# A change to a kernel

A Trainium2 kernel in raw Bass. Each change is traced through the code before it is run; then its result is given, and at the end why.

## The kernel

This version passes the check below.

~~~python
import concourse.bass as bass
from concourse import mybir
from contextlib import ExitStack
P = 128
EPS = 1e-8
F32 = mybir.dt.float32
ACT = mybir.ActivationFunctionType
ALU = mybir.AluOpType
def build(nc, xT_in, condT_in, Wx, Wh, bT, bC, w, outT):
    D, B, SEQ = xT_in.shape
    K = D // P
    G = 4
    Q = P // G
    I_, F_, O_, G_ = range(G)
    PAIR = 2
    TURNED = (I_, G_)
    STILL = (F_, O_)
    T = 4
    ROWS = T * B
    NBODY = SEQ // T
    CELL = 8
    AT_I, AT_F, AT_G, AT_HALF, AT_C = 0, 1, 2, 4, 5
    WARM = 32
    AT_X = 256
    NOUT = 512
    NCH = SEQ // NOUT
    ctx = ExitStack()
    with ctx:
        def sb(name, shape):
            return ctx.enter_context(nc.sbuf_tensor(name, shape, F32))
        def sem(name):
            return ctx.enter_context(nc.semaphore(name))
        wx_sb = sb("wx_sb", [P, K, G * D])
        wh_sb = sb("wh_sb", [P, K, G * D])
        bias_sb = sb("bias_sb", [P, PAIR * D])
        bias_col = sb("bias_col", [P, PAIR * K])
        picks = sb("picks", [P, Q])
        xh = sb("xh", [P, K, B, SEQ + 2 * T])
        xp = sb("xp", [P, K, ROWS])
        hst = sb("hst", [P, K, T * ROWS])
        gates = sb("gates", [P, K, B, CELL])
        junk = sb("junk", [P, K, B, G])
        ogate = sb("ogate", [P, K, B])
        zeros = sb("zeros", [P, P])
        tanhc = sb("tanhc", [P, K, B])
        warmed = sb("warmed", [P, 1])
        condT = sb("condT", [P, K, B])
        ysq = sb("ysq", [P, K, B])
        yscale = sb("yscale", [P, K, B])
        w_sb = sb("w_sb", [P, K, D])
        wsq = sb("wsq", [P, K, D])
        demod = sb("demod", [P, K, B])
        wmod = sb("wmod", [P, B, K, D])
        ores = sb("ores", [P, 2, NOUT])
        pA = [ctx.enter_context(nc.psum_tensor(f"pA{j}", [P, 512], F32)) for j in range(K)]
        pB = ctx.enter_context(nc.psum_tensor("pB", [P, K, PAIR, 512], F32))
        pS = ctx.enter_context(nc.psum_tensor("pS", [P, K, 512], F32))
        pT = [pB[:, j, 0, :] for j in range(K)]
        sums = [pB[:, j, 1, :] for j in range(K)] + [pS[:, j, :] for j in range(K)]
        pD, pX, pO = pS[:, 0, :], pT[0][:, AT_X:AT_X + PAIR * K * ROWS], pA
        x_begun, x_loaded, cond_loaded, w_loaded, wx_loaded, wh_loaded, bias_loaded = (sem(n) for n in (
            "x_begun", "x_loaded", "cond_loaded", "w_loaded", "wx_loaded", "wh_loaded", "bias_loaded"))
        out_written = [sem(f"out_written{n}") for n in range(2)]
        bias_zeroed, buffers_zeroed, operands_ready = (sem(n) for n in (
            "bias_zeroed", "buffers_zeroed", "operands_ready"))
        ys_ready, squares_ready, demod_summed, demod_added, demod_rooted, demod_ready, wmod_ready = (sem(n) for n in (
            "ys_ready", "squares_ready", "demod_summed", "demod_added", "demod_rooted", "demod_ready", "wmod_ready"))
        picks_zeroed, xp_ready, x_summed, zeros_ready, filled, xh_ready, layer_summed, result_ready = (sem(n) for n in (
            "picks_zeroed", "xp_ready", "x_summed", "zeros_ready", "filled", "xh_ready", "layer_summed", "result_ready"))
        sums_ready = [sem(f"sums_ready{j}") for j in range(K)]
        osum_ready = [sem(f"osum_ready{j}") for j in range(K)]
        turned_and_fsum_ready = [sem(f"turned_and_fsum_ready{j}") for j in range(K)]
        gates_ready = [sem(f"gates_ready{j}") for j in range(K)]
        x_edged = sem("x_edged")
        x_carried = [sem(f"x_carried{n}") for n in range(PAIR)]
        cell_ready = [sem(f"cell_ready{j}") for j in range(K)]
        tanh_ready = [sem(f"tanh_ready{j}") for j in range(K)]
        h_ready = [sem(f"h_ready{j}") for j in range(K)]
        block = ctx.enter_context(nc.Block())
        XCUT = [0, 64, 384, 704, SEQ]
        UNITS = [(b, ch, o) for ch in range(NCH) for b in range(B) for o in range(K)]
        def two(of, c, j, step):
            return of.rearrange("p (g d) -> p g d", d=D)[:, ::step, j * P + c * Q:j * P + (c + 1) * Q]
        def tile(of, c, j, g):
            lo = g * D + j * P + c * Q
            return of[:, lo:lo + Q]
        def h_slot(t):
            return (ROWS + B) * t
        @block.sync
        def _(sp):
            sp.dma_start(wx_sb[:, :, :], Wx.rearrange("(k p) g -> p k g", p=P)).then_inc(wx_loaded, 16)
            for k in range(K):
                sp.dma_start(xh[:, k, :, 1:1 + XCUT[1]], xT_in[k * P:(k + 1) * P, :, 0:XCUT[1]]).then_inc(x_begun, 16)
            sp.wait_ge(h_ready[0], 2 * T)
            for lo, hi in zip(XCUT[1:], XCUT[2:]):
                for k in range(K):
                    sp.dma_start(xh[:, k, :, 1 + lo:1 + hi], xT_in[k * P:(k + 1) * P, :, lo:hi]).then_inc(x_loaded, 16)
            sp.dma_start(w_sb[:, :, :], w.rearrange("(k p) o -> p k o", p=P)).then_inc(w_loaded, 16)
            for n, (b, ch, o) in enumerate(UNITS):
                sp.wait_ge(result_ready, n + 1)
                sp.dma_start(outT[o * P:(o + 1) * P, b, ch * NOUT:(ch + 1) * NOUT], ores[:, n % 2, :]).then_inc(out_written[n % 2], 16)
            for n in range(2):
                sp.wait_ge(out_written[n], 16 * (len(UNITS) // 2))
        @block.gpsimd
        def _(pool):
            pool.memset(bias_sb[:, :], 0.0).then_inc(bias_zeroed, 1)
            pool.memset(xh[:, :, :, 0:1], 0.0).then_inc(x_edged, 1)
            pool.memset(xh[:, :, :, 1 + SEQ:SEQ + 2 * T], 0.0).then_inc(xh_ready, T)
            def spread(t):
                pool.tensor_copy(xp[:, :, :].rearrange("p k (t b) -> p k b t", b=B), xh[:, :, :, t]).then_inc(xp_ready, 1)
            pool.wait_ge(x_edged, 1)
            pool.wait_ge(x_begun, 16 * K)
            spread(slice(0, T))
            pool.wait_ge(filled, 1)
            spread(slice(T, 2 * T))
            def bodies(lo, hi, aside=None):
                with pool.Fori(lo, hi) as it:
                    for s in range(T):
                        for j in range(K):
                            pool.wait_ge(h_ready[j], it * T + (s + 2))
                        at = h_slot((s + 2) % T)
                        now = xh[:, :, :, bass.ds(it * T + (s + 1), 1)]
                        pool.tensor_tensor(now, now, hst[:, :, at:at + B].unsqueeze(3), ALU.add).then_inc(xh_ready, 1)
                    pool.wait_ge(filled, it + 2)
                    spread(bass.ds(it * T + 2 * T, T))
                    if aside is not None:
                        aside()
            def squares(k):
                pool.tensor_tensor(wsq[:, k, :], w_sb[:, k, :], w_sb[:, k, :], ALU.mult).then_inc(squares_ready, 1)
            def modulated(b, k):
                pool.tensor_tensor(wmod[:, b, k, :], w_sb[:, k, :], yscale[:, k, b:b + 1].broadcast_to([P, D]),
                                   ALU.mult).then_inc(wmod_ready, 1)
            EARLY = XCUT[1] // T - 3
            bodies(0, EARLY)
            pool.wait_ge(x_loaded, 16 * K * (len(XCUT) - 2))
            pool.wait_ge(w_loaded, 16)
            pool.wait_ge(ys_ready, 1)
            for k in range(K):
                bodies(EARLY + k, EARLY + k + 1, lambda: squares(k))
            for n in range(B * K):
                bodies(EARLY + K + n, EARLY + K + n + 1, lambda: modulated(n // K, n % K))
            bodies(EARLY + K + B * K, NBODY)
        @block.scalar
        def _(act):
            act.dma_start(wh_sb[:, :, :], Wh.rearrange("(k p) g -> p k g", p=P)).then_inc(wh_loaded, 16)
            act.dma_start(condT[:, :, :], condT_in.rearrange("p (k b) -> p k b", k=K)).then_inc(cond_loaded, 16)
            act.wait_ge(bias_zeroed, 1)
            for n, g in enumerate(TURNED):
                act.dma_start(bias_sb[0:1, n * D:(n + 1) * D], bT[:, g * D:(g + 1) * D]).then_inc(bias_loaded, 16)
            act.dma_start(bias_col[:, :], bC[:, F_ * K:(O_ + 1) * K]).then_inc(bias_loaded, 16)
            act.wait_ge(zeros_ready, 1)
            act.activation(warmed[:, :], zeros[:, 0:1], ACT.Sigmoid)
            with act.Fori(0, NBODY) as it:
                for s in range(T):
                    t = (s + 1) % T
                    cols = slice(B * t, B * (t + 1))
                    for j in range(K):
                        act.wait_ge(turned_and_fsum_ready[j], it * (2 * T) + 2 * (s + 1))
                        act.activation(gates[:, j, :, 0:2 * PAIR].rearrange("p b (q a) -> p a q b", a=PAIR),
                                       pB[:, j, :, 0:PAIR * Q].rearrange("p a (q r) -> p a q r", q=PAIR)[:, :, :, cols],
                                       ACT.Sigmoid).then_inc(gates_ready[j], 1)
                    for j in range(K):
                        act.wait_ge(osum_ready[j], it * T + (s + 1))
                        act.activation(ogate[:, j, :], sums[K + j][:, cols], ACT.Sigmoid)
                        act.wait_ge(cell_ready[j], it * T + (s + 1))
                        act.activation(tanhc[:, j, :], gates[:, j, :, AT_C], ACT.Tanh, scale=2.0).then_inc(tanh_ready[j], 1)
            act.wait_ge(demod_added, 1)
            act.activation(demod[:, :, :], demod[:, :, :], ACT.Sqrt).then_inc(demod_rooted, 1)
        @block.tensor
        def _(pe):
            def fill_bias(j):
                for c in range(G):
                    last = pe.matmul(pA[j][c * Q:(c + 1) * Q, 0:PAIR * Q].rearrange("p (g u) -> p g u", u=Q), picks[:, :],
                                     two(bias_sb[:, :], c, j, 1), start=True, stop=False, skip_group_check=True)
                return last
            def fill_x(j, k):
                for c in range(G):
                    last = pe.matmul(pA[j][c * Q:c * Q + ROWS, 0:PAIR * Q].rearrange("p (g u) -> p g u", u=Q), xp[:, k, :],
                                     two(wx_sb[:, k, :], c, j, G_), start=False, stop=False, skip_group_check=True)
                return last
            def sum_x(n, k):
                for c in range(G):
                    last = pe.matmul(pX[c * Q:(c + 1) * Q, n * ROWS:(n + 1) * ROWS], tile(wx_sb[:, k, :], c, n % K, STILL[n // K]),
                                     xp[:, k, :], start=(k == 0), stop=(k == K - 1), skip_group_check=True)
                return last
            XSUMS = [(n, k) for n in range(PAIR * K) for k in range(K)]
            def turned(t, j, k):
                lo, M = ROWS * t, B * (t + 1)
                for c in range(G):
                    last = pe.matmul(pA[j][c * Q:c * Q + M, 0:PAIR * Q].rearrange("p (g u) -> p g u", u=Q), hst[:, k, lo:lo + M],
                                     two(wh_sb[:, k, :], c, j, G_), start=False, stop=True, skip_group_check=True)
                return last
            def turned_one(t, j, k, n):
                lo, M = ROWS * t, B * (t + 1)
                for c in range(G):
                    last = pe.matmul(pA[j][c * Q:c * Q + M, n * Q:(n + 1) * Q], hst[:, k, lo:lo + M],
                                     tile(wh_sb[:, k, :], c, j, TURNED[n]), start=False, stop=True, skip_group_check=True)
                return last
            def still(t, g, j, k, cs=range(G)):
                n = STILL.index(g) * K + j
                for c in cs:
                    last = pe.matmul(sums[n][c * Q:(c + 1) * Q, B * t:B * (t + 1)], tile(wh_sb[:, k, :], c, j, g),
                                     hst[:, k, h_slot(t):h_slot(t) + B], start=False, stop=True, skip_group_check=True)
                return last
            def filler(start):
                pe.matmul(pA[0][0:Q, P:2 * P], picks[:, :], zeros[:, :], start=start, stop=True, skip_group_check=True)
            pe.wait_ge(zeros_ready, 1)
            pe.wait_ge(operands_ready, 1)
            for n in range(PAIR * K):
                for c in range(G):
                    pe.matmul(sums[n][c * Q:(c + 1) * Q, 0:PAIR * Q], picks[:, :], zeros[:, 0:PAIR * Q], start=True, stop=True)
            for _ in range(WARM):
                filler(True)
            pe.wait_ge(operands_ready, 3)
            for j in range(K):
                fill_bias(j)
            pe.wait_ge(xp_ready, 1)
            for n, k in XSUMS:
                last = sum_x(n, k)
            last.then_inc(x_summed, 1)
            for j in range(K):
                for k in range(K):
                    last = fill_x(j, k)
            last.then_inc(filled, 1)
            pe.wait_ge(operands_ready, 4)
            for n in range(PAIR):
                pe.wait_ge(x_carried[n], 1)
            with pe.Fori(0, NBODY) as it:
                for s in range(T):
                    t = (s + 1) % T
                    pe.wait_ge(h_ready[0], it * T + (s + 1))
                    turned(t, 0, 0)
                    turned_one(t, 1, 0, 0)
                    pe.wait_ge(h_ready[1], it * T + (s + 1))
                    turned(t, 0, 1).then_inc(sums_ready[0], 1)
                    turned_one(t, 1, 0, 1)
                    turned(t, 1, 1).then_inc(sums_ready[1], 1)
                    if t == 0:
                        pe.wait_ge(x_carried[0], it + 2)
                    for j in range(K):
                        still(t, F_, j, 0)
                        still(t, F_, j, 1).then_inc(turned_and_fsum_ready[j], 1)
                    if t == 0:
                        pe.wait_ge(x_carried[1], it + 2)
                    for j in range(K):
                        still(t, O_, j, 0)
                        still(t, O_, j, 1).then_inc(osum_ready[j], 1)
                    if s < PAIR:
                        if s == 0:
                            pe.wait_ge(xp_ready, it + 2)
                        pe.wait_ge(gates_ready[0], it * T + (s + 1))
                        for n, k in XSUMS[s * len(XSUMS) // PAIR:(s + 1) * len(XSUMS) // PAIR]:
                            last = sum_x(n, k)
                        if s == PAIR - 1:
                            last.then_inc(x_summed, 1)
                    elif t == T - 1:
                        pe.wait_ge(gates_ready[1], it * T + (s + 1))
                        for j in range(K):
                            fill_bias(j)
                        for j in range(K):
                            for k in range(K):
                                last = fill_x(j, k)
                        last.then_inc(filled, 1)
                    else:
                        pe.wait_ge(xh_ready, it * T + (2 * T - 1))
                        pe.wait_ge(gates_ready[0], it * T + (s + 1))
                        filler(False)
            pe.wait_ge(squares_ready, K)
            pe.wait_ge(x_carried[1], NBODY + 1)
            pe.wait_ge(h_ready[0], SEQ + 1)
            for o in range(K):
                for k in range(K):
                    last = pe.matmul(pD[:, o * B:(o + 1) * B], wsq[:, k, o * P:(o + 1) * P], ysq[:, k, :],
                                     start=(k == 0), stop=(k == K - 1))
            last.then_inc(demod_summed, 1)
            pe.wait_ge(wmod_ready, B * K)
            pe.wait_ge(xh_ready, T + SEQ)
            for n, (b, ch, o) in enumerate(UNITS):
                if n >= 2:
                    pe.wait_ge(result_ready, n - 1)
                for k in range(K):
                    last = pe.matmul(pO[n % 2][:, :], wmod[:, b, k, o * P:(o + 1) * P],
                                     xh[:, k, b, 1 + ch * NOUT:1 + (ch + 1) * NOUT], start=(k == 0), stop=(k == K - 1))
                last.then_inc(layer_summed, 1)
        @block.vector
        def _(dve):
            dve.memset(picks[:, :], 0.0).then_inc(picks_zeroed, 1)
            dve.memset(zeros[:, :], 0.0).then_inc(zeros_ready, 1)
            dve.wait_ge(picks_zeroed, 1)
            dve.memset(picks[0:1, 0:ROWS], 1.0).then_inc(operands_ready, 1)
            dve.memset(gates[:, :, :, :], 0.0).then_inc(buffers_zeroed, 1)
            dve.memset(hst[:, :, :], 0.0).then_inc(buffers_zeroed, 1)
            dve.wait_ge(buffers_zeroed, 2)
            dve.memset(gates[:, :, :, AT_HALF:AT_HALF + 1], -0.5)
            dve.wait_ge(cond_loaded, 16)
            dve.tensor_scalar(yscale[:, :, :], condT[:, :, :], 1.0 / D ** 0.5, None, ALU.mult).then_inc(ys_ready, 1)
            dve.wait_ge(ys_ready, 1)
            dve.tensor_tensor(ysq[:, :, :], yscale[:, :, :], yscale[:, :, :], ALU.mult)
            g_cols = slice(G_ * D, (G_ + 1) * D)
            dve.wait_ge(bias_loaded, 16 * 3)
            dve.tensor_scalar(bias_sb[0:1, D:PAIR * D], bias_sb[0:1, D:PAIR * D], 2.0, None, ALU.mult).then_inc(operands_ready, 1)
            dve.wait_ge(wx_loaded, 16)
            dve.tensor_scalar(wx_sb[:, :, g_cols], wx_sb[:, :, g_cols], 2.0, None, ALU.mult).then_inc(operands_ready, 1)
            dve.wait_ge(wh_loaded, 16)
            dve.tensor_scalar(wh_sb[:, :, g_cols], wh_sb[:, :, g_cols], 2.0, None, ALU.mult).then_inc(operands_ready, 1)
            for j in range(K):
                dve.tensor_copy(hst[:, j, h_slot(1):h_slot(1) + B], condT[:, j, :]).then_inc(h_ready[j], 1)
            def carry_x(n):
                at = n * K * ROWS
                into = pS if n else pB[:, :, 1, :]
                dve.tensor_tensor(into[:, :, 0:ROWS], pX[:, at:at + K * ROWS].rearrange("p (j r) -> p j r", r=ROWS),
                                  bias_col[:, n * K:(n + 1) * K].unsqueeze(2).broadcast_to([P, K, ROWS]),
                                  ALU.add).then_inc(x_carried[n], 1)
            dve.wait_ge(x_summed, 1)
            for n in range(PAIR):
                carry_x(n)
            with dve.Fori(0, NBODY) as it:
                for s in range(T):
                    t = (s + 1) % T
                    for j in range(K):
                        dve.wait_ge(sums_ready[j], it * T + (s + 1))
                        dve.transpose(pT[j][:, 0:PAIR * Q], pA[j][:, 0:PAIR * Q]).then_inc(turned_and_fsum_ready[j], 1)
                    for j in range(K):
                        dve.wait_ge(gates_ready[j], it * T + (s + 1))
                        for b in range(B):
                            cell = dve.tensor_tensor_reduce(
                                out=junk[:, j, b, :], in0=gates[:, j, b, AT_I:AT_F + 1].unsqueeze(2).broadcast_to([P, 2, 2]),
                                in1=gates[:, j, b, AT_G:AT_G + 6].rearrange("p (a c) -> p a c", a=2)[:, :, ::2],
                                scale=1.0, scalar=0.0, op0=ALU.mult, op1=ALU.add,
                                accum_out=gates[:, j, b, AT_C:AT_C + 1])
                        cell.then_inc(cell_ready[j], 1)
                    if t == T - 1:
                        dve.wait_ge(x_summed, it + 2)
                        carry_x(0)
                    at = h_slot((t + 1) % T)
                    for j in range(K):
                        dve.wait_ge(tanh_ready[j], it * T + (s + 1))
                        dve.tensor_tensor(hst[:, j, at:at + B], tanhc[:, j, :], ogate[:, j, :], ALU.mult).then_inc(h_ready[j], 1)
                    if t == T - 1:
                        carry_x(1)
            dve.wait_ge(demod_summed, 1)
            dve.tensor_scalar(demod[:, :, :], pD[:, 0:K * B].rearrange("p (o b) -> p o b", o=K), EPS, None,
                              ALU.add).then_inc(demod_added, 1)
            dve.wait_ge(demod_rooted, 1)
            dve.reciprocal(demod[:, :, :], demod[:, :, :]).then_inc(demod_ready, 1)
            dve.wait_ge(demod_ready, 1)
            for n, (b, ch, o) in enumerate(UNITS):
                dve.wait_ge(layer_summed, n + 1)
                if n >= 2:
                    dve.wait_ge(out_written[n % 2], 16 * (n // 2))
                dve.scalar_tensor_tensor(out=ores[:, n % 2, :], in0=pO[n % 2][:, :], scalar=demod[:, o, b:b + 1],
                                         in1=xh[:, o, b, 1 + ch * NOUT:1 + (ch + 1) * NOUT], op0=ALU.mult,
                                         op1=ALU.add).then_inc(result_ready, 1)
def kernel(**inputs):
    import numpy as _np
    import concourse.bacc as _bacc
    from concourse import mybir as _mybir
    from concourse.bass_utils import run_bass_kernel_spmd as _run
    x = _np.asarray(inputs["x"])
    b, seq, d = x.shape
    laid = {
        "xT": _np.ascontiguousarray(x.transpose(2, 0, 1)),
        "condT": _np.ascontiguousarray(_np.asarray(inputs["cond_1024"]).T.reshape(d // 128, 128, b).transpose(1, 0, 2).reshape(128, -1)),
        "Wx": _np.ascontiguousarray(inputs["L0_cond_Wx"]),
        "Wh": _np.ascontiguousarray(inputs["L0_cond_Wh"]),
        "bT": _np.ascontiguousarray(_np.asarray(inputs["L0_cond_b"]).reshape(1, 4 * d)),
        "bC": _np.ascontiguousarray(_np.asarray(inputs["L0_cond_b"]).reshape(4 * d // 128, 128).T),
        "w": _np.ascontiguousarray(inputs["L1_cond_weight"]),
    }
    nc = _bacc.Bacc("TRN2", target_bir_lowering=False, num_devices=1)
    arrays, args = {}, []
    for name, a in laid.items():
        arrays[f"in_{name}_dram"] = a
        args.append(nc.dram_tensor(f"in_{name}_dram", a.shape, _mybir.dt.from_np(a.dtype), kind="ExternalInput").ap())
    args.append(nc.dram_tensor("outT_dram", (d, b, seq), _mybir.dt.float32, kind="ExternalOutput").ap())
    build(nc, *args)
    r = _run(nc, [arrays], core_ids=[0])
    return _np.ascontiguousarray(r.results[0]["outT_dram"].transpose(1, 2, 0))
~~~

## The check

Each version is built for the chip and then run in the instruction-level simulator with its race detector on. The run must end, and the outputs must be finite and agree with the reference within bounds. A version can fail by a data race, a semaphore race, a deadlock, NaN or inf, wrong values, a read of memory that it has not written, or a refusal by the build. The simulator fills memory that was never written with NaN and refuses most reads of bytes that still belong to an earlier tile.

## Change 1, to the kernel above

~~~diff
--- before.py
+++ after.py
@@ -6,7 +6,7 @@
 F32 = mybir.dt.float32
 ACT = mybir.ActivationFunctionType
 ALU = mybir.AluOpType
-def build(nc, xT_in, condT_in, Wx, Wh, bT, bC, w, outT):
+def build(nc, xT_in, condT_in, Wx, Wh, bR, bC, w, outT):
     D, B, SEQ = xT_in.shape
     K = D // P
     G = 4
@@ -21,6 +21,7 @@
     CELL = 8
     AT_I, AT_F, AT_G, AT_HALF, AT_C = 0, 1, 2, 4, 5
     WARM = 32
+    FILL = (1, 1, 1, 2)
     AT_X = 256
     NOUT = 512
     NCH = SEQ // NOUT
@@ -32,7 +33,7 @@
             return ctx.enter_context(nc.semaphore(name))
         wx_sb = sb("wx_sb", [P, K, G * D])
         wh_sb = sb("wh_sb", [P, K, G * D])
-        bias_sb = sb("bias_sb", [P, PAIR * D])
+        bias_rows = sb("bias_rows", [P, K, PAIR * Q])
         bias_col = sb("bias_col", [P, PAIR * K])
         picks = sb("picks", [P, Q])
         xh = sb("xh", [P, K, B, SEQ + 2 * T])
@@ -61,8 +62,7 @@
         x_begun, x_loaded, cond_loaded, w_loaded, wx_loaded, wh_loaded, bias_loaded = (sem(n) for n in (
             "x_begun", "x_loaded", "cond_loaded", "w_loaded", "wx_loaded", "wh_loaded", "bias_loaded"))
         out_written = [sem(f"out_written{n}") for n in range(2)]
-        bias_zeroed, buffers_zeroed, operands_ready = (sem(n) for n in (
-            "bias_zeroed", "buffers_zeroed", "operands_ready"))
+        buffers_zeroed, operands_ready = (sem(n) for n in ("buffers_zeroed", "operands_ready"))
         ys_ready, squares_ready, demod_summed, demod_added, demod_rooted, demod_ready, wmod_ready = (sem(n) for n in (
             "ys_ready", "squares_ready", "demod_summed", "demod_added", "demod_rooted", "demod_ready", "wmod_ready"))
         picks_zeroed, xp_ready, x_summed, zeros_ready, filled, xh_ready, layer_summed, result_ready = (sem(n) for n in (
@@ -71,7 +71,8 @@
         osum_ready = [sem(f"osum_ready{j}") for j in range(K)]
         turned_and_fsum_ready = [sem(f"turned_and_fsum_ready{j}") for j in range(K)]
         gates_ready = [sem(f"gates_ready{j}") for j in range(K)]
-        x_edged = sem("x_edged")
+        x_edged, rows_doubled, rows_cleared = (sem(n) for n in ("x_edged", "rows_doubled", "rows_cleared"))
+        rows_reset = [sem(f"rows_reset{j}") for j in range(K)]
         x_carried = [sem(f"x_carried{n}") for n in range(PAIR)]
         cell_ready = [sem(f"cell_ready{j}") for j in range(K)]
         tanh_ready = [sem(f"tanh_ready{j}") for j in range(K)]
@@ -103,7 +104,6 @@
                 sp.wait_ge(out_written[n], 16 * (len(UNITS) // 2))
         @block.gpsimd
         def _(pool):
-            pool.memset(bias_sb[:, :], 0.0).then_inc(bias_zeroed, 1)
             pool.memset(xh[:, :, :, 0:1], 0.0).then_inc(x_edged, 1)
             pool.memset(xh[:, :, :, 1 + SEQ:SEQ + 2 * T], 0.0).then_inc(xh_ready, T)
             def spread(t):
@@ -144,9 +144,7 @@
         def _(act):
             act.dma_start(wh_sb[:, :, :], Wh.rearrange("(k p) g -> p k g", p=P)).then_inc(wh_loaded, 16)
             act.dma_start(condT[:, :, :], condT_in.rearrange("p (k b) -> p k b", k=K)).then_inc(cond_loaded, 16)
-            act.wait_ge(bias_zeroed, 1)
-            for n, g in enumerate(TURNED):
-                act.dma_start(bias_sb[0:1, n * D:(n + 1) * D], bT[:, g * D:(g + 1) * D]).then_inc(bias_loaded, 16)
+            act.dma_start(bias_rows[:, :, :], bR).then_inc(bias_loaded, 16)
             act.dma_start(bias_col[:, :], bC[:, F_ * K:(O_ + 1) * K]).then_inc(bias_loaded, 16)
             act.wait_ge(zeros_ready, 1)
             act.activation(warmed[:, :], zeros[:, 0:1], ACT.Sigmoid)
@@ -159,6 +157,8 @@
                         act.activation(gates[:, j, :, 0:2 * PAIR].rearrange("p b (q a) -> p a q b", a=PAIR),
                                        pB[:, j, :, 0:PAIR * Q].rearrange("p a (q r) -> p a q r", q=PAIR)[:, :, :, cols],
                                        ACT.Sigmoid).then_inc(gates_ready[j], 1)
+                    if t == T - 1:
+                        act.activation(pA[1][:, 0:PAIR * Q], bias_rows[:, 1, :], ACT.Copy).then_inc(rows_reset[1], 1)
                     for j in range(K):
                         act.wait_ge(osum_ready[j], it * T + (s + 1))
                         act.activation(ogate[:, j, :], sums[K + j][:, cols], ACT.Sigmoid)
@@ -168,11 +168,6 @@
             act.activation(demod[:, :, :], demod[:, :, :], ACT.Sqrt).then_inc(demod_rooted, 1)
         @block.tensor
         def _(pe):
-            def fill_bias(j):
-                for c in range(G):
-                    last = pe.matmul(pA[j][c * Q:(c + 1) * Q, 0:PAIR * Q].rearrange("p (g u) -> p g u", u=Q), picks[:, :],
-                                     two(bias_sb[:, :], c, j, 1), start=True, stop=False, skip_group_check=True)
-                return last
             def fill_x(j, k):
                 for c in range(G):
                     last = pe.matmul(pA[j][c * Q:c * Q + ROWS, 0:PAIR * Q].rearrange("p (g u) -> p g u", u=Q), xp[:, k, :],
@@ -202,27 +197,32 @@
                     last = pe.matmul(sums[n][c * Q:(c + 1) * Q, B * t:B * (t + 1)], tile(wh_sb[:, k, :], c, j, g),
                                      hst[:, k, h_slot(t):h_slot(t) + B], start=False, stop=True, skip_group_check=True)
                 return last
-            def filler(start):
-                pe.matmul(pA[0][0:Q, P:2 * P], picks[:, :], zeros[:, :], start=start, stop=True, skip_group_check=True)
+            def clear(of):
+                for c in range(G):
+                    pe.matmul(of[c * Q:(c + 1) * Q, 0:PAIR * Q], picks[:, :], zeros[:, 0:PAIR * Q], start=True, stop=True)
+            def filler(count):
+                for _ in range(count):
+                    pe.matmul(pA[0][0:Q, P:2 * P], picks[:, :], zeros[:, :], start=False, stop=True, skip_group_check=True)
             pe.wait_ge(zeros_ready, 1)
             pe.wait_ge(operands_ready, 1)
             for n in range(PAIR * K):
-                for c in range(G):
-                    pe.matmul(sums[n][c * Q:(c + 1) * Q, 0:PAIR * Q], picks[:, :], zeros[:, 0:PAIR * Q], start=True, stop=True)
-            for _ in range(WARM):
-                filler(True)
-            pe.wait_ge(operands_ready, 3)
+                clear(sums[n])
             for j in range(K):
-                fill_bias(j)
+                last = clear(pA[j])
+            filler(WARM)
+            pe.matmul(pA[K - 1][0:Q, P:2 * P], picks[:, :], zeros[:, :], start=False, stop=True,
+                      skip_group_check=True).then_inc(rows_cleared, 1)
+            pe.wait_ge(operands_ready, 2)
             pe.wait_ge(xp_ready, 1)
             for n, k in XSUMS:
                 last = sum_x(n, k)
             last.then_inc(x_summed, 1)
             for j in range(K):
+                pe.wait_ge(rows_reset[j], 1)
                 for k in range(K):
                     last = fill_x(j, k)
             last.then_inc(filled, 1)
-            pe.wait_ge(operands_ready, 4)
+            pe.wait_ge(operands_ready, 3)
             for n in range(PAIR):
                 pe.wait_ge(x_carried[n], 1)
             with pe.Fori(0, NBODY) as it:
@@ -253,18 +253,18 @@
                             last = sum_x(n, k)
                         if s == PAIR - 1:
                             last.then_inc(x_summed, 1)
+                        filler(FILL[s])
                     elif t == T - 1:
-                        pe.wait_ge(gates_ready[1], it * T + (s + 1))
                         for j in range(K):
-                            fill_bias(j)
-                        for j in range(K):
+                            pe.wait_ge(rows_reset[j], it + 2)
                             for k in range(K):
                                 last = fill_x(j, k)
                         last.then_inc(filled, 1)
+                        filler(FILL[s])
                     else:
                         pe.wait_ge(xh_ready, it * T + (2 * T - 1))
                         pe.wait_ge(gates_ready[0], it * T + (s + 1))
-                        filler(False)
+                        filler(FILL[s])
             pe.wait_ge(squares_ready, K)
             pe.wait_ge(x_carried[1], NBODY + 1)
             pe.wait_ge(h_ready[0], SEQ + 1)
@@ -297,8 +297,14 @@
             dve.wait_ge(ys_ready, 1)
             dve.tensor_tensor(ysq[:, :, :], yscale[:, :, :], yscale[:, :, :], ALU.mult)
             g_cols = slice(G_ * D, (G_ + 1) * D)
-            dve.wait_ge(bias_loaded, 16 * 3)
-            dve.tensor_scalar(bias_sb[0:1, D:PAIR * D], bias_sb[0:1, D:PAIR * D], 2.0, None, ALU.mult).then_inc(operands_ready, 1)
+            def reset_rows(j):
+                return dve.tensor_copy(pA[j][:, 0:PAIR * Q], bias_rows[:, j, :])
+            dve.wait_ge(bias_loaded, 16 * 2)
+            dve.tensor_scalar(bias_rows[:, :, Q:PAIR * Q], bias_rows[:, :, Q:PAIR * Q], 2.0, None, ALU.mult).then_inc(rows_doubled, 1)
+            dve.wait_ge(rows_doubled, 1)
+            dve.wait_ge(rows_cleared, 1)
+            for j in range(K):
+                reset_rows(j).then_inc(rows_reset[j], 1)
             dve.wait_ge(wx_loaded, 16)
             dve.tensor_scalar(wx_sb[:, :, g_cols], wx_sb[:, :, g_cols], 2.0, None, ALU.mult).then_inc(operands_ready, 1)
             dve.wait_ge(wh_loaded, 16)
@@ -320,6 +326,9 @@
                     for j in range(K):
                         dve.wait_ge(sums_ready[j], it * T + (s + 1))
                         dve.transpose(pT[j][:, 0:PAIR * Q], pA[j][:, 0:PAIR * Q]).then_inc(turned_and_fsum_ready[j], 1)
+                    if t == T - 1:
+                        dve.wait_ge(turned_and_fsum_ready[0], it * (2 * T) + 2 * (s + 1))
+                        reset_rows(0).then_inc(rows_reset[0], 1)
                     for j in range(K):
                         dve.wait_ge(gates_ready[j], it * T + (s + 1))
                         for b in range(B):
@@ -363,7 +372,7 @@
         "condT": _np.ascontiguousarray(_np.asarray(inputs["cond_1024"]).T.reshape(d // 128, 128, b).transpose(1, 0, 2).reshape(128, -1)),
         "Wx": _np.ascontiguousarray(inputs["L0_cond_Wx"]),
         "Wh": _np.ascontiguousarray(inputs["L0_cond_Wh"]),
-        "bT": _np.ascontiguousarray(_np.asarray(inputs["L0_cond_b"]).reshape(1, 4 * d)),
+        "bR": _np.ascontiguousarray(_np.repeat(_np.asarray(inputs["L0_cond_b"]).reshape(4, d // 128, 4, 32)[0::3].transpose(2, 1, 0, 3), 32, axis=0).reshape(128, d // 128, 64)),
         "bC": _np.ascontiguousarray(_np.asarray(inputs["L0_cond_b"]).reshape(4 * d // 128, 128).T),
         "w": _np.ascontiguousarray(inputs["L1_cond_weight"]),
     }
~~~

### Trace

**Step 1. Diff, in order.**
- `bT` becomes `bR` in the `build` signature. `FILL = (1, 1, 1, 2)` is new.
- `bias_sb [P, PAIR*D]` becomes `bias_rows [P, K, PAIR*Q]`.
- Semaphore `bias_zeroed` goes. `rows_doubled`, `rows_cleared` and `rows_reset[j]` arrive.
- gpsimd loses the bias memset.
- scalar: one `bias_rows` DMA replaces two. At `t == T - 1` a Copy writes `pA[1][:, 0:64]`.
- tensor: `fill_bias` goes. `clear` covers `pA[j]`, `filler` takes a count and never starts a group, and `rows_cleared` is signalled. `operands_ready` thresholds become 1, 2, 3. `fill_x` waits on `rows_reset[j]`, the `gates_ready[1]` wait goes, and fillers follow every step.
- vector: doubles `bias_rows`, resets both banks in the prologue, and resets `pA[0]` each body at `t == T - 1`.
- host: the `bR` array.

**Step 2. Sizes.** Banks are K + 2K + K = 4K, which is 8 for K = 2, so D = 256. `reset_rows(0)` plus the Copy on `pA[1]` therefore cover both banks. `bias_rows` takes 2·64·4 = 512 bytes per partition against 2048 before, so SBUF shrinks.

**Step 3. Does `bR` hold the right numbers?** `reshape(4, 2, 4, 32)` indexes gate, j, c, u. `[0::3]` keeps gates 0 and 3, which are `TURNED = (I_, G_)`. `transpose(2, 1, 0, 3)` gives c, j, g, u, and the repeat by 32 on axis 0 makes 128 rows. Partition 32c+r, slice j, column 32g+u holds b[g, j·128 + c·32 + u], exactly what `two(bias_sb, c, j, 1)` delivered. Columns `Q:PAIR*Q` are gate G and are doubled, as before. Rows from ROWS to 31 of a quadrant now hold bias instead of zero, but the gates activation picks `cols` below `B*T = ROWS`, so nothing reads them. `laid` keeps its key order, so the fifth argument is `bR`.

**Step 4. Prologue bits.** Can a matmul with `start=False` add onto values that VectorE wrote? The Trainium skill's PSUM page says engine writes neither set nor clear the written bits, and that a matmul without the start flag adds where the bit is set. `clear(pA[j])` writes columns 0:64 on all 32 rows of each of four quadrants with `start=True`, so those bits are set. What clears them later? `filler` now has `start=False`; `sum_x` starts in `pX`, which lies in bank `pB[:, 0, 0]`; the final `pO` matmuls come after the loop. Bits in `pA[·][:, 0:64]` stay set throughout the loop, so the bias survives `fill_x`. The filler at columns 128:256 meets clear bits first and overwrites NaN with 0, then adds 0.

**Step 5. Prologue order.** PE needs `zeros_ready` and `operands_ready` 1, both from the earliest VectorE instructions. The skill's TensorE page states that matmuls complete in program order, so the `pA[K-1]` matmul carrying `rows_cleared` ends after every clear and warm filler. VectorE waits `bias_loaded` 32: exactly two DMAs of 16, hence both landed. It doubles, waits `rows_doubled` 1 (closing the same-engine read after write), waits `rows_cleared` 1, and writes both banks. PE meanwhile may run `sum_x` in `pB`, a different bank. `fill_x(0, ·)` waits `rows_reset[0]` 1 and touches only `pA[0]` while VectorE may be in `pA[1]`. `operands_ready` counts picks 1, wx 2, wh 3; PE waits 2 before reading `wx_sb` and 3 before `wh_sb`. No cycle: VectorE reaches the wx scaling without needing anything beyond `rows_cleared` from PE, and the scalar queue's DMAs carry no wait.

**Step 6. `clear` has no return.** `last = clear(pA[j])` leaves None, but `last = sum_x(n, k)` replaces it before `.then_inc(x_summed, 1)`.

**Step 7. `pA[0]` in the body, it = 0, s = 2 (t = 3).** VectorE transposes both banks, then waits `turned_and_fsum_ready[0]` at 6. Two steps gave 4; this step gives one from the transpose and one from `still(t, F_, 0, 1)`. Reaching 6 needs both, so the read of `pA[0]` has ended before `reset_rows(0)` writes. Could a next-step increment stand in? PE's step 3 needs `h_ready` that VectorE issues after this wait, so no. PE's F stills at t = 3 have no `x_carried` wait, so the wait is reachable. PE's last `pA[0]` write, `turned(3, 0, 1)`, precedes that still. PE then waits `rows_reset[0]` ≥ 2 (prologue 1 plus this one) before `fill_x(0, ·)`. Body 5 gives wait 46 = 5·8 + 6 and reset 7; the last body follows the same pattern.

**Step 8. `pA[1]` by ScalarE.** The Copy follows the j = 1 gates activation, which waited `turned_and_fsum_ready[1]`, including the transpose of `pA[1]`. PE's `turned(3, 1, 1)` precedes `sums_ready[1]`, which precedes that transpose. So neither engine is in that bank. PE waits `rows_reset[1]` ≥ it + 2. The count mixes one VectorE increment with ScalarE's, but the first ScalarE one depends on body 0, which PE enters after its wait for 1. An fp32 Copy from SBUF to PSUM is legal, and the skill's ScalarE page puts copy in every table set. `bias_rows` is final by then, since the transposes come after the doubling was waited for.

**Step 9. The removed `gates_ready[1]` wait.** It kept PE out of `pA` until the transposes were read. `rows_reset[1]` fires after the j = 1 gates activation's `turned_and_fsum_ready[1]` wait, and `rows_reset[0]` covers `pA[0]`. Next-step writes to F sums still sit behind `h_ready[0]`, which needs `tanh_ready[0]`, queued on ScalarE after both gates activations.

**Step 10. New fillers in `pA[0]`.** At s = 0, 1, 3 they follow `gates_ready[0]` of that step, which implies the `pA[0]` transpose ended. At s = 2 they follow `rows_reset[0]` ≥ it + 2 and the fills. The next transpose waits `sums_ready[0]`, later in PE order. The s = 1 filler precedes the s = 2 still that guards `reset_rows(0)`. No bank is shared in time.

**Step 11. Tail and gpsimd.** `pO = pA` starts groups afresh after `h_ready[0]` SEQ + 1. The removed bias memset took only `bias_zeroed` with it, and its sole waiter is gone. `x_edged` is still awaited before `spread`.

**Step 12. Weighing.** No fault was found. The riskiest access is `reset_rows(0)` over `pA[0]` just transposed on the same engine, closed by `dve.wait_ge(turned_and_fsum_ready[0], it * (2 * T) + 2 * (s + 1))`. Accumulation onto engine-written bias is closed by `clear(pA[j])`. The version is expected to pass.

Verdict before the run: it passes the check (chance of passing: 90 in 100).

### Result

The version passed the check. It also gave the right result on a Trainium2 chip.

## Why change 1 passed

A near version failed with a semaphore race:

~~~text
SemaphoreRace: DVE (I-946) waits for semaphore $131 turned_and_fsum_ready1 >= 5, which can be met by PE (I-736) (incremented it to 5) and also by DVE (I-940) (incremented it to 6): on hardware the wait may pass after either.
~~~

From that version to this one (the hunks that bear on the fault; 5 others are left out):

~~~diff
--- before.py
+++ after.py
@@ -159,4 +158,6 @@
                                        pB[:, j, :, 0:PAIR * Q].rearrange("p a (q r) -> p a q r", q=PAIR)[:, :, :, cols],
                                        ACT.Sigmoid).then_inc(gates_ready[j], 1)
+                    if t == T - 1:
+                        act.activation(pA[1][:, 0:PAIR * Q], bias_rows[:, 1, :], ACT.Copy).then_inc(rows_reset[1], 1)
                     for j in range(K):
                         act.wait_ge(osum_ready[j], it * T + (s + 1))
@@ -326,6 +328,6 @@
                         dve.transpose(pT[j][:, 0:PAIR * Q], pA[j][:, 0:PAIR * Q]).then_inc(turned_and_fsum_ready[j], 1)
                     if t == T - 1:
-                        dve.wait_ge(turned_and_fsum_ready[1], it * (2 * T) + (2 * s + 1))
-                        reset_rows()
+                        dve.wait_ge(turned_and_fsum_ready[0], it * (2 * T) + 2 * (s + 1))
+                        reset_rows(0).then_inc(rows_reset[0], 1)
                     for j in range(K):
                         dve.wait_ge(gates_ready[j], it * T + (s + 1))
~~~

The place most easily broken is the per-body overwrite of `pA[j][:, 0:PAIR * Q]` just after VectorE's transpose reads it. Each `turned_and_fsum_ready[j]` gets two increments a step, from the transpose and from PE's `still(t, F_, j, 1)`, with no order between them.

In the near version VectorE waited on `turned_and_fsum_ready[1]` for `it * (2 * T) + (2 * s + 1)`, which is 5 at it = 0, s = 2. Four came from two earlier steps, so one of the two new increments suffices. The message says this: PE made it 5 and DVE 6, and on hardware the wait may pass after either. A pass on PE's increment alone would say nothing about the transpose of `pA[1]`.

Here the wait is on `turned_and_fsum_ready[0]` for `it * (2 * T) + 2 * (s + 1)`, which is 6, the total of both producers, so no single one can stand in. `pA[1]` is rewritten by ScalarE after its own wait for 6 on index 1. PE's refill waits `rows_reset[j]` for it + 2.

The race rule comes from the message. That the engine-written bias survives `start=False` matmuls rests on the Trainium skill's PSUM page and on `clear(pA[j])` setting the bits.

The trace in hindsight. Step 7 decided it: it counted 4 + 2 = 6 and saw that 6 needs both increments; step 8 did the same for `pA[1]`.

Step 3 is false in "so nothing reads them": `dve.transpose(pT[j][:, 0:PAIR * Q], pA[j][:, 0:PAIR * Q])` reads all 32 rows of each quadrant. Only the gates activation skips transposed columns from ROWS on, so harmlessness stands. B is not printed, so whether such rows exist is open.

Step 5 is false in saying that PE may meanwhile run `sum_x`, and that `fill_x(0, ·)` may run while VectorE is in `pA[1]`. Both come after PE's `pe.wait_ge(operands_ready, 2)`, and the increment to 2 sits on the `wx_sb` scaling, which VectorE issues after both `reset_rows(j)`. Both resets are therefore over by then, which makes the prologue safer than the step says.

The recount of step 7's middle trip holds: 5·8 + 6 = 46, reset 7. The simulator pass settles the doubts over races and deadlock for the simulator; the separate chip run gave the right result, which supports steps 4 and 8 on engine-written PSUM.

To carry over. When a wait is added on a semaphore that two engines each increment by 1 without order, and neither increment is ordered after the wait or already known complete to the waiting engine, check that its value is the full total of both for that step; a value one short can be met by either, and proves neither one's work done.
